# A change to a kernel

A Trainium2 kernel in raw Bass. Each change is traced through the code before it is run; then its result is given, and at the end why.

## The inputs

From the reference program:

~~~python
kernel_name = 'mk_gnn_resnorm_d1_gnn_r8_849a8b'
_drawn_inputs = setup_inputs
def setup_inputs(seed: int=0):
    np.random.seed(seed)
    _w = jnp.asarray
    def _rec_inputs():
        import jax
        import jax.numpy as jnp
        _gk = jax.random.key(seed)
        x = -0.0005121 + 1.001 * jax.random.normal(jax.random.fold_in(_gk, 1), (12500, 32), jnp.float32)
        src = jax.random.randint(jax.random.fold_in(_gk, 2), (400000,), 0, 12500, jnp.int32)
        dst = jax.random.randint(jax.random.fold_in(_gk, 3), (400000,), 0, 12500, jnp.int32)
        _o = jnp.argsort(dst, stable=True)
        src = src[_o]
        dst = dst[_o]
        edge_attr_32 = -9.77346e-05 + 0.999888 * jax.random.normal(jax.random.fold_in(_gk, 12), (400000, 32), jnp.float32)
        return (x, src, dst, edge_attr_32)
    x, src, dst, edge_attr_32 = _rec_inputs()
    def _L0_gnn_setup():
        import jax, jax.numpy as jnp
        import numpy as np
        N_NODES = 12500
        N_EDGES = 200000
        D = 32
        key = jax.random.key(seed)
        k1, k2, k3, k4, k5 = jax.random.split(key, 5)
        node_inputs = jax.random.normal(k1, (N_NODES, D), dtype=jnp.float32)
        edge_inputs = jax.random.normal(k2, (N_EDGES, D), dtype=jnp.float32)
        src = jax.random.randint(k3, (N_EDGES,), 0, N_NODES, dtype=jnp.int32)
        dst = jax.random.randint(k4, (N_EDGES,), 0, N_NODES, dtype=jnp.int32)
        lim = 1.0 / np.sqrt(D)
        W = jax.random.uniform(k5, (D, D), minval=-lim, maxval=lim, dtype=jnp.float32)
        b = jnp.zeros((D,), dtype=jnp.float32)
        eps = jnp.zeros((1,), dtype=jnp.float32)
        return {'node_inputs': node_inputs, 'edge_inputs': edge_inputs, 'src': src, 'dst': dst, 'W': W, 'b': b, 'eps': eps}
    _L0_gnn_all = _L0_gnn_setup()
    _L0_gnn_in = {k: v for k, v in _L0_gnn_all.items() if k in ('W', 'b', 'eps')}
    del _L0_gnn_all
    return {'x': x, 'src': src, 'dst': dst, 'edge_attr_32': edge_attr_32, 'L0_gnn_W': _L0_gnn_in['W'], 'L0_gnn_b': _L0_gnn_in['b'], 'L0_gnn_eps': _L0_gnn_in['eps']}
def setup_inputs(seed=0):
    import zlib
    import numpy as np
    out = dict(_drawn_inputs(seed))
    spreads = {'L0_gnn_b': (0.0, 0.708)}
    factors = {}
    for name, (base, spread) in spreads.items():
        noise = np.random.default_rng([zlib.crc32(name.encode()), seed]).standard_normal(out[name].shape)
        drawn = base * np.exp(spread * noise) if base else spread * noise
        out[name] = jnp.asarray(drawn.astype(out[name].dtype))
    for name, factor in factors.items():
        out[name] = (out[name] * factor).astype(out[name].dtype)
    return out
~~~

## The kernel

This version passes the check below. Parts that the changes do not touch are left out, as marked.

~~~python
import concourse.bass as bass
from concourse import mybir
from collections import namedtuple
from contextlib import ExitStack
Step = namedtuple("Step", "s u inside turns")
P = 128
PARTS = 3
def gnn_kernel(nc, x, src, dst, edge, weight, bias, eps, out):
    F32, I32, BF16 = mybir.dt.float32, mybir.dt.int32, mybir.dt.bfloat16
    F16, U16 = mybir.dt.float16, mybir.dt.uint16
    ALU, ACT, AX = mybir.AluOpType, mybir.ActivationFunctionType, mybir.AxisListType
    NODES, D = x.shape
    EDGES = src.shape[0]
    LOOK = 7
    POOLED = 7
    TILES = LOOK + POOLED
    SHORT = EDGES // P % TILES
    BATCH, FIRST = P * TILES, P * SHORT
    ROWS = (EDGES - FIRST) // BATCH
    BATCHES = ROWS + 1
    RING = 4
    ROW = TILES * D
    EVEN = 32
    BUCKETS = EVEN
    SUBS = NODES // (P * EVEN)
    SPLIT = SUBS * P * EVEN
    REST = NODES - SPLIT
    KEPT = -(-REST // EVEN)
    HALF = P // 2
    CAP = HALF - KEPT
    SLOTS = BUCKETS * CAP
    COLS = P * LOOK
    SIDE = P // D
    GROUPS = EVEN // 2
    KEYS = GROUPS // SIDE
    BLOCKS = (SUBS + 1) * EVEN
    FOUND = SIDE * D
    FOUND_BANK = 512 // FOUND
    RUN = 2 * CAP
    DVE_SUBS = SUBS - 1
    DVE_KEYS = KEYS - 2
    WINDOW = 40
    WINDOWS = -(-NODES // WINDOW)
    PAD = NODES + WINDOW
    FOUND_PARTS = PARTS * D
    SPANS = 2
    SUMS = SPANS * D
    CLEARS = 4
    EARLY = 8
    HEAD, FROM, TO = 4, -3, ROWS + 3
    ROUNDS = (ROWS - 3 - HEAD) // RING
    TAIL = HEAD + ROUNDS * RING
    NP = 125
# ... lines 54 to 58 left out
    ZRING = 4
# ... lines 60 to 73 left out
    dst_first = dst[0:FIRST].rearrange("(p j) -> p j", j=SHORT)
# ... lines 75 to 78 left out
    HALF_ROWS = [(0, 0, P), (1, P, ROWS)]
    looked_rows = src[FIRST:].rearrange("(b e) -> b e", e=BATCH)[:, P * POOLED:BATCH]
    dst_rows_v = dst[FIRST:].rearrange("(b e) -> b e", e=BATCH)
# ... lines 82 to 84 left out
    with ctx:
        def sb(name, shape, dt=F32):
            return ctx.enter_context(nc.sbuf_tensor(name, shape, dt))
        def ps(name, cols=512):
            return ctx.enter_context(nc.psum_tensor(name, [P, cols], F32))
        def sem(name):
            return ctx.enter_context(nc.semaphore(name))
# ... lines 92 to 96 left out
        xparts = sb("xparts", [P, BLOCKS, PARTS, D], BF16)
        oh1_store = sb("oh1", [P, SUBS * EVEN * D * 2], BF16)
# ... lines 99 to 112 stand in the diff
        slot_row = sb("slot_row", [BUCKETS, 2, CAP], F16)
# ... lines 114 to 119 stand in the diff
        src_f = sb("src_f", [P, 2, COLS])
        src_sb = sb("src_sb", [P, ROWS, LOOK], I32)
        bits_store = sb("bits", [P, 64, LOOK], I32)
        dst_rows = sb("dst_rows", [P, 2, BATCH], I32)
        dst_first_sb = sb("dst_first_sb", [P, SHORT + 1], I32)
# ... lines 125 to 127 left out
        iota = sb("iota", [P, P], F16)
        lane_blocks = sb("lane_blocks", [P, KEYS, P], F16)
        kept_rows = sb("kept_rows", [P, HALF], BF16)
# ... lines 131 to 133 left out
        before = sb("before", [P, P], F16)
        ones = sb("ones", [P, P], F16)
# ... lines 136 to 140 left out
        bias_row = sb("bias_row", [1, SIDE, D])
# ... lines 142 to 145 left out
        scale = sb("scale", [P, 1])
        w_rep = sb("w_rep", [D, P])
# ... lines 148 to 151 left out
        rel_min = sb("rel_min", [P, 1])
        bad = sb("bad", [P, 1])
# ... lines 154 to 156 left out
        far = sb("far", [P, TILES])
        passes_done = sb("passes_done", [1, 1])
# ... lines 159 to 165 stand in the diff
        oh1 = oh1_store[:, 0:SUBS * SLOTS].rearrange("p (j c) -> p j c", j=SUBS)
        x_stage = oh1_store[:, :].bitcast(F32).rearrange("p (c f) -> p c f", f=D)
        kept_stage = slots[0:KEPT, :, :].rearrange("p s c -> p (s c)").bitcast(F32)[:, 0:EVEN * D].rearrange("p (b f) -> p b f", f=D)
        x_sb = aggX[0:NP, 0:NT * P].rearrange("p (t c) -> p t c", c=P)
        y_sb = xparts[0:NP, :, :, :].rearrange("p b n f -> p (b n f)").bitcast(F32)[:, 0:NT * P].rearrange("p (t c) -> p t c", c=P)
        src_rows = oh2[:, :, :].rearrange("p b c -> p (b c)").bitcast(I32).rearrange("p (h c) -> p h c", h=2)
        rel_rows = src_f[:, :, :].rearrange("p h c -> p (h c)").bitcast(F16).rearrange("p (h c) -> p h c", h=2)
        keys_i = keys[:, :, :].rearrange("p s c -> p (s c)").bitcast(I32)
        iota_i = keys_i[:, 0:P]
        lanes_i = keys_i[:, P:P + KEYS]
        lane_bits = keys_i[:, P + KEYS:P + KEYS + 2]
        xT = [found[:, 0:512], found[:, 512:1024]]
        zT = l1
        z = [found[:, 0:512], found[:, 512:1024], ranks, win]
        zT_sb = msg
# ... lines 181 to 187 stand in the diff
        index_loaded = [sem(f"index_loaded{s}") for s in range(RING)]
        edges_loaded = [sem(f"edges_loaded{s}") for s in range(RING)]
# ... lines 190 to 196 left out
        ob_ready = sem("ob_ready")
        ranks_ready = sem("ranks_ready")
        counts_ready = sem("counts_ready")
        rank_ready = sem("rank_ready")
# ... lines 201 to 207 stand in the diff
        key_written = sem("key_written")
        slots_loaded = [sem(f"slots_loaded{s}") for s in range(2)]
# ... lines 210 to 213 left out
        keys_squared = sem("keys_squared")
        oh2_act_ready = sem("oh2_act_ready")
        l1_ready = sem("l1_ready")
        table_ready = sem("table_ready")
        oh2_ready = sem("oh2_ready")
        blocks_looked = sem("blocks_looked")
        mask_ready = sem("mask_ready")
# ... lines 221 to 231 left out
        dst_loaded = sem("dst_loaded")
        dst_first_loaded = sem("dst_first_loaded")
# ... lines 234 to 239 left out
        weights_loaded = sem("weights_loaded")
        small_loaded = sem("small_loaded")
# ... lines 242 to 283 left out
        def has(st, ahead, count):
            return st.inside or 0 <= st.s + ahead < count
        def slot_of(st, ahead, n):
            return (st.u + ahead) % n
# ... lines 288 to 295 left out
        def wait_count(eng, semaphore, count):
            if not (isinstance(count, int) and count <= 0):
                eng.wait_ge(semaphore, count)
# ... lines 299 to 306 left out
        def of_row(store, row):
            return store[:, bass.ds(row, 1), :].rearrange("p o t -> p (o t)")
        def each(values, tiles, n):
            return values.rearrange("p (t o) -> p t o", o=1).to_broadcast([P, tiles, n])
        def count_up(store, tiles, n):
            return store[:, 0:n].rearrange("p (o c) -> p o c", o=1).to_broadcast([P, tiles, n])
        def lanes_of(b, times, n):
            return lane_blocks[:, b:b + 1, 0:n].to_broadcast([P, times, n])
        def win_sums(g):
# ... lines 316 to 322 stand in the diff
        def turned_nodes(k):
            return found[:, (k % 2) * 512:(k % 2 + 1) * 512].rearrange("p (t b) -> p t b", t=2)
# ... lines 325 to 333 left out
        def take_nodes(copy, eng, k):
            eng.wait_ge(nodes_turned, k + 1)
            copy(rel[:, 0:ROWS, 2 * k:2 * k + 2].rearrange("p b t -> p t b"), turned_nodes(k)[:, :, 0:ROWS]).then_inc(nodes_taken[k % 2], 1)
# ... lines 337 to 339 left out
        def _(sp):
            for h, b0, b1 in HALF_ROWS:
                sp.dma_start(src_rows[0:b1 - b0, h, :], looked_rows[b0:b1, :]).then_inc(src_loaded[h], 16)
# ... lines 343 to 353 stand in the diff
                    sp.wait_ge(rows_gathered[slot], gathered(slot, use - 1))
                    sp.dma_start(index[slot][:, :], one(src_pooled, st.s + 3)).then_inc(index_loaded[slot], 16)
            def load_edges(st):
                if has(st, 3, BATCHES):
                    b, slot = st.s + 3, slot_of(st, 3, RING)
                    if not (isinstance(b, int) and b < RING):
                        sp.wait_ge(relu_ready, b - RING + 1)
                    if isinstance(b, int) and b == 0:
                        sp.dma_start(msg[0][:, 0:SHORT * D], edge_first).then_inc(edges_loaded[0], 16)
# ... lines 363 to 365 left out
            def spread_keys(st):
                if has(st, 2, ROWS):
                    r, two, four = st.s + 2, slot_of(st, 2, 2), slot_of(st, 2, RING)
                    sp.wait_ge(key_ready, r + 1)
                    sp.dma_start(key_dram[four].rearrange("(p t) -> p t", t=LOOK), key[:, two, :]).then_inc(key_written, 16)
            def spread_slots(st):
                if has(st, 2, ROWS):
                    r, two, four = st.s + 2, slot_of(st, 2, 2), slot_of(st, 2, RING)
                    sp.wait_ge(slots_copied, r + 1)
                    sp.dma_start(slot_dram[four].rearrange("(b c) -> b c", c=CAP), slot_row[:, two, :]).then_inc(slots_written, 16)
                    sp.wait_ge(key_written, (r + 1) * 16)
                    sp.dma_start(keys[:, four, :], key_dram[four:four + 1, :].to_broadcast([P, COLS])).then_inc(keys_loaded[four], 16)
# ... lines 378 to 380 left out
                    sp.dma_start(slots[:, two, :], slot_dram[four:four + 1, :].to_broadcast([P, SLOTS])).then_inc(slots_loaded[two], 16)
            def step(st):
# ... lines 383 to 390 stand in the diff
            reach = sp.value_load(far_flag[0:1, 0:1], min_val=0, max_val=P * 3)
            with sp.If(reach >= 1):
                sp.wait_ge(far_added, 1)
                sp.dma_start(far_index[:, 0:SHORT], src_first).then_inc(far_loaded, 16)
                sp.dma_start(far_dst[:, 0:SHORT], dst_first).then_inc(far_loaded, 16)
                sp.dma_start(msg[0][:, 0:SHORT * D], edge_first).then_inc(far_loaded, 16)
# ... lines 397 to 437 left out
        def _(dve):
            own_steps = [0]
            def own(ins):
                own_steps[0] += 1
                ins.then_inc(setup_step, 1)
                dve.wait_ge(setup_step, own_steps[0])
            nc.vector.memset(kept_stage, 0.0).then_inc(stage_cleared, 1)
            nc.vector.memset(zeros[:, :], 0.0).then_inc(zeros_ready, 1)
            nc.vector.memset(ones[:, :].bitcast(U16), 0x3C00)
            nc.vector.memset(one_row[:, :], 1.0)
# ... lines 448 to 454 stand in the diff
            nc.vector.tensor_copy(rank_iota, iota_i[:, 0:CAP])
            nc.vector.tensor_copy(win_iota, iota_i[:, 0:WINDOW])
            own(nc.vector.tensor_copy(lanes[:, :], lanes_i))
            own(nc.vector.tensor_scalar(lane_bits[:, 1:2], lanes_i[:, 0:1], D - 1, None, ALU.bitwise_and))
            own(nc.vector.tensor_copy(lane_feature[:, :], lane_bits[:, 1:2]))
            nc.vector.tensor_scalar(fold[:, :], iota_i[:, 0:D], lane_feature[:, 0:1], None, ALU.is_equal)
            nc.vector.tensor_copy(lane_blocks[:, :, :], lanes[:, :].rearrange("p (b o) -> p b o", o=1).to_broadcast([P, KEYS, P]))
# ... lines 462 to 465 left out
            nc.vector.tensor_scalar(ident[:, :], iota_i, lanes[:, 0:1], None, ALU.is_equal).then_inc(ident_ready, 1)
            dve.wait_ge(ident_ready, 1)
            def describe(some):
                n, count = src_sb[:, some, :], some.stop - some.start
# ... lines 470 to 472 left out
                own(nc.vector.tensor_tensor(bucket[:, some, :], bucket[:, some, :], t, ALU.max))
                own(nc.vector.tensor_scalar(t, n, EVEN.bit_length() - 1, None, ALU.logical_shift_right))
                nc.vector.tensor_copy(place[:, some, :], t)
                own(nc.vector.scalar_tensor_tensor(key_base[:, some, :], t, float(SUBS * P), t, ALU.is_ge, ALU.mult))
                own(nc.vector.tensor_scalar(key_base[:, some, :], key_base[:, some, :], float(CAP - SUBS * P), 0.0, ALU.add, ALU.max))
                own(nc.vector.tensor_scalar(t, n, EVEN - SIDE, 4, ALU.bitwise_and, ALU.logical_shift_left))
# ... lines 479 to 484 stand in the diff
                    last = nc.vector.tensor_copy(src_sb[:, some, tiles].rearrange("p b t -> p t b"), turned_sources(k)[:, 0:tiles.stop - tiles.start, some])
                return last
            dve.wait_ge(sources_turned, 2)
            own(take_sources(slice(0, EARLY)))
            describe(slice(0, EARLY))
            def split_x():
# ... lines 491 to 495 left out
                for g, (stage, parts) in enumerate(groups):
                    dve.wait_ge(x_mid, g + 1)
                    done = nc.vector.tensor_tensor(parts[:, :, 2, :], stage, parts[:, :, 1, :], ALU.subtract)
                done.then_inc(xparts_ready, 1)
            def prepare_weights():
# ... lines 501 to 511 left out
                for i in range(NEAR):
                    at = slice(i * D, (i + 1) * D)
                    done = nc.vector.scalar_tensor_tensor(wx[at, at], wb[at, :], scale[at, 0:1], ident_c[at, :], ALU.mult, ALU.add)
                done.then_inc(wb_ready, 1)
            def place_nodes():
                dve.wait_ge(dst_loaded, 32)
                for h, b0, b1 in HALF_ROWS:
                    for g in range(SPANS):
                        last = nc.vector.tensor_copy(base_col[0:b1 - b0, h, g:g + 1], dst_rows[0:b1 - b0, h, g * P * POOLED:g * P * POOLED + 1])
                own(last)
                for h, b0, b1 in HALF_ROWS:
                    for g, n in (0, P * POOLED), (P * POOLED, P * LOOK):
                        nc.vector.tensor_scalar(rel_rows[0:b1 - b0, h, g:g + n], dst_rows[0:b1 - b0, h, g:g + n],
                                                base_col[0:b1 - b0, h, (g > 0):(g > 0) + 1], None, ALU.subtract).then_inc(nodes_ready, 1)
                dve.wait_ge(dst_first_loaded, 32)
                own(nc.vector.tensor_copy(base_first[:, :], dst_first_sb[:, SHORT:SHORT + 1]))
                nc.vector.tensor_scalar(rel[:, ROWS, 0:SHORT], dst_first_sb[:, 0:SHORT], base_first[:, 0:1], None, ALU.subtract)
# ... lines 529 to 531 left out
                for g in range(SPANS):
                    nc.vector.tensor_copy(base_row[:, g, 0:ROWS], win[0:1, g * ROWS:(g + 1) * ROWS])
# ... lines 534 to 540 stand in the diff
                    wait_count(dve, products_ready, r)
                    nc.vector.tensor_tensor(ob[:, :, :], count_up(rank_iota, LOOK, BUCKETS), each(of_row(bucket, r), LOOK, BUCKETS),
                                            ALU.is_equal).then_inc(ob_ready, 1)
            def count_before(st):
                if has(st, 2, ROWS):
# ... lines 546 to 558 stand in the diff
                    wait_count(dve, slots_ready, r)
                    nc.vector.tensor_tensor(placed[:, :, :], ob[:, :, :], each(of_row(place, r), LOOK, BUCKETS), ALU.mult).then_inc(products_ready, 1)
            def give_key(st):
# ... lines 562 to 584 stand in the diff
                    r, four = st.s, slot_of(st, 0, RING)
                    if b == 0:
                        if isinstance(r, int) and r == 0:
                            dve.wait_ge(sources_cast, 2)
                        dve.wait_ge(keys_loaded[four], uses(st, 0) * 16 + 16)
# ... lines 590 to 605 stand in the diff
                    two = slot_of(st, -1, 2)
                    nc.vector.copy_predicated(picked[:, :, :], mask[:, two, :, k:k + 1].bitcast(U16).to_broadcast([P, LOOK, D]),
                                              found[:, 0:LOOK * FOUND].rearrange("p (t s f) -> p t s f", t=LOOK, s=SIDE)[:, :, k, :]).then_inc(picked_ready, 1)
            def after_pick(st, k):
                if has(st, -1, ROWS):
                    dve.wait_ge(picked_ready, (st.s - 1) * SIDE + (k + 1))
            def add_rows(st):
                if has(st, 0, BATCHES):
                    m, slot, use = st.s, slot_of(st, 0, RING), uses(st, 0)
# ... lines 615 to 620 stand in the diff
                        done.then_inc(sums_ready, 1)
            def add_looked(st):
                if has(st, -1, ROWS):
                    slot = slot_of(st, 0, RING)
                    looked = slice(POOLED * D, ROW)
                    after_pick(st, SIDE - 1)
                    nc.vector.tensor_tensor(msg[slot][:, looked], picked[:, :, :].rearrange("p t f -> p (t f)"), msg[slot][:, looked], ALU.add).then_inc(sums_ready, 1)
            def mark(which, n):
                return nc.vector.tensor_tensor(onehots[:, 0:n, :], count_up(win_iota, n, WINDOW), each(which, n, WINDOW), ALU.is_equal)
            def mark_batch(st):
                if has(st, 0, BATCHES):
# ... lines 632 to 634 left out
                    mark(of_row(rel, row_of(m))[:, 0:n], n).then_inc(onehot_ready, 1)
            def add_window(st, g):
                if has(st, -2, BATCHES):
                    m = st.s - 2
                    count = m - g
# ... lines 640 to 646 left out
                    wait_count(dve, win_added[g], count)
                    at = aggX[g * D:(g + 1) * D, bass.ds(base, WINDOW)]
                    nc.vector.tensor_tensor(at, at, win_sums(g), ALU.add).then_inc(win_added[g], 1)
            def step(st):
                add_window(st, 0)
                add_window(st, 1)
# ... lines 653 to 677 stand in the diff
                        take_sources(slice(EARLY, ROWS)).then_inc(sources_taken, 1)
                        dve.wait_ge(sources_taken, 1)
                        split_x()
                        prepare_weights()
                    if st.s == FROM + 2:
                        place_nodes()
                    if 0 <= st.s < HEAD:
                        count = -(-(ROWS - EARLY) // HEAD)
                        describe(slice(EARLY + st.s * count, min(EARLY + (st.s + 1) * count, ROWS)))
                    if st.s == ROWS:
                        find_far()
# ... lines 689 to 695 stand in the diff
            dve.wait_ge(bad_summed, 1)
            nc.vector.tensor_copy(far_flag[:, :], ranks[0:1, 0:1]).then_inc(flag_ready, 1)
            dve.wait_ge(flag_ready, 1)
            reach = dve.value_load(far_flag[0:1, 0:1], min_val=0, max_val=P * 3)
            with dve.If(reach >= 1):
                nc.vector.memset(aggX[0:SUMS, :], 0.0).then_inc(far_added, 1)
                def add_far(b, n, gathered):
# ... lines 703 to 705 left out
                    nc.vector.tensor_tensor(msg[0][:, 0:n * D], far_rows[:, 0:n * D], msg[0][:, 0:n * D], ALU.add).then_inc(far_sums, 1)
                    nc.vector.tensor_copy(far_n, far_dst[:, 0:n]).then_inc(far_step, 1)
                    with dve.Fori(0, WINDOWS) as w:
# ... lines 709 to 714 left out
                        at = aggX[0:len(spans_of(n)) * D, bass.ds(w * WINDOW, WINDOW)]
# ... lines 716 to 721 left out
            for k in range(len(ROUNDS_OUT) + 1):
                if k < len(ROUNDS_OUT):
                    t0, per = ROUNDS_OUT[k]
                    dve.wait_ge(sq_ready, k + 1)
                    nc.vector.tensor_reduce(var[:, t0 * NEAR:(t0 + per) * NEAR], nodes_of(sq_of(k)), AX.X, ALU.add).then_inc(var_ready, 1)
                if k >= 1:
# ... lines 728 to 732 left out
                    nc.vector.tensor_tensor(nodes_of(y_sb[:, t0:t0 + per, :].rearrange("p t c -> p (t c)")), nodes_of(z_of(k - 1)),
                                            rstd[:, t].rearrange("p (n o) -> p n o", o=1).to_broadcast([NP, per * NEAR, D]),
                                            ALU.mult).then_inc(out_ready, 1)
        @block.scalar
        def _(act):
            for j in range(SUBS):
                act.dma_start(x_stage[:, j * EVEN:(j + 1) * EVEN, :].rearrange("p b f -> p (b f)"), x_even[j]).then_inc(stage_loaded[j], 16)
            act.wait_ge(stage_cleared, 1)
            act.dma_start(kept_stage[0:KEPT - 1, :, :].rearrange("p b f -> p (b f)"),
# ... lines 742 to 751 stand in the diff
            def round_x(part, done):
                for j in range(SUBS):
# ... lines 754 to 757 left out
                    nc.scalar.copy(xparts[:, j * EVEN:(j + 1) * EVEN, part, :], x_stage[:, j * EVEN:(j + 1) * EVEN, :]).then_inc(done, 1)
                if part == 0:
                    act.wait_ge(stage_loaded[SUBS], 32)
                else:
                    act.wait_ge(x_rest, SUBS + 1)
                nc.scalar.copy(xparts[0:KEPT, SUBS * EVEN:BLOCKS, part, :], kept_stage).then_inc(done, 1)
            round_x(0, x_high)
            def turn_x():
                for k, (t0, n) in enumerate(ROUNDS_OUT):
                    act.wait_ge(xT_ready, k + 1)
                    nc.scalar.copy(x_turned[:, t0:t0 + n, :].rearrange("c t p -> c (t p)"), xT_round(k)).then_inc(x_copied, 1)
            def clear_sums(k):
                if k == 0:
                    act.wait_ge(zeros_ready, 1)
# ... lines 772 to 784 stand in the diff
                    wait_count(act, slots_written, (r - 1) * 16)
                    act.wait_ge(slots_ready, r + 1)
                    nc.scalar.copy(slot_row[:, two, :], slot_ps).then_inc(slots_copied, 1)
            def relu(st):
                if has(st, 0, BATCHES):
                    m, slot = st.s, slot_of(st, 0, RING)
# ... lines 791 to 794 left out
            def square_slots(st):
                if has(st, 1, ROWS):
                    r, two = st.s + 1, slot_of(st, 1, 2)
                    act.wait_ge(slots_loaded[two], pair_uses(st, 1) * 16 + 16)
                    wait_count(act, l1_ready, r * KEYS)
                    if isinstance(r, int) and r == 0:
                        act.wait_ge(xparts_ready, 1)
                    nc.scalar.activation(oh1[:, DVE_SUBS, :], slots[:, two, :], ACT.Square,
                                         bias=minus_lanes[:, DVE_SUBS:DVE_SUBS + 1]).then_inc(slots_squared, 1)
            def mark_slots(st):
                if has(st, 1, ROWS):
                    act.wait_ge(slots_squared, st.s + 2)
                    at = oh1[:, DVE_SUBS, :]
                    nc.scalar.activation(at, at, ACT.Relu, scale=-2.0, bias=1.0).then_inc(oh1_act_ready, 1)
            def square_keys(st, b):
                if has(st, 0, ROWS):
                    r, four = st.s, slot_of(st, 0, RING)
                    if b == DVE_KEYS:
                        if isinstance(r, int) and r == 0:
                            act.wait_ge(sources_cast, 2)
# ... lines 815 to 824 stand in the diff
                    for k in range(1, TILES // 2, 2):
# ... lines 826 to 835 stand in the diff
                mark_slots(st)
                if not st.inside:
                    if st.s == FROM + 1:
                        round_x(1, x_mid)
                        turn_x()
                    if FROM + 2 <= st.s < FROM + 2 + CLEARS // 2:
# ... lines 842 to 873 left out
        def _(pe):
# ... lines 875 to 882 left out
            def turn_x():
                pe.wait_ge(x_loaded, 16)
                for k, (t0, n) in enumerate(ROUNDS_OUT):
                    if k >= 2:
                        pe.wait_ge(x_copied, k - 1)
                    for i in range(n):
                        last = nc.tensor.transpose(xT_round(k)[:, i * NP:(i + 1) * NP], x_sb[:, t0 + i, :], ident[0:NP, 0:NP])
                    last.then_inc(xT_ready, 1)
            def turn_nodes():
                pe.wait_ge(nodes_ready, 2 * SPANS)
                pe.wait_ge(x_copied, len(ROUNDS_OUT))
                for k in range(TILES // 2):
                    if k >= 2:
                        pe.wait_ge(nodes_taken[k % 2], k // 2)
                    for t in range(2):
                        j = 2 * k + t
                        at = j if j < POOLED else j - POOLED
                        for h, b0, b1 in HALF_ROWS:
                            span = rel_rows[0:b1 - b0, h, :].rearrange("b (g p t) -> b g t p", g=SPANS, t=LOOK)[:, j // POOLED, at, :]
                            last = nc.tensor.matmul(turned_nodes(k)[:, t, b0:b1], span, ident_half[0:b1 - b0, 0:b1 - b0], start=True, stop=True)
                    last.then_inc(nodes_turned, 1)
                pe.wait_ge(wb_ready, 1)
                for g in range(SPANS):
                    for h, b0, b1 in HALF_ROWS:
                        last = nc.tensor.matmul(win[0:1, g * ROWS + b0:g * ROWS + b1], base_col[0:b1 - b0, h, g:g + 1], ident[0:b1 - b0, 0:b1 - b0], start=True, stop=True)
                last.then_inc(bases_spread, 1)
                for h in range(2):
                    pe.wait_ge(nodes_taken[h], (TILES // 2 + 1 - h) // 2)
            def prepare_weights():
                pe.wait_ge(weights_loaded, 16 * (P // D))
                nc.tensor.matmul(win[:, 0:D], w_rep[:, :], ident[0:D, 0:D], start=True, stop=True).then_inc(w_ready, 1)
                pe.wait_ge(bias_ready, 1)
                nc.tensor.matmul(win[:, D:D + 1], bias_row[:, :, :].rearrange("o r f -> o (r f)"), one_row[:, 0:1], start=True, stop=True).then_inc(w_ready, 1)
            def place_kept():
                pe.wait_ge(xparts_ready, 1)
# ... lines 918 to 925 stand in the diff
                    pe.wait_ge(oh1_ready, r + 1)
# ... lines 927 to 939 stand in the diff
            def look_in_table(st, b):
                if has(st, 0, ROWS):
                    r = st.s
                    if b == 0:
                        wait_count(pe, picked_ready, r * SIDE)
# ... lines 945 to 958 stand in the diff
            def sum_tiles(n):
                for g, tiles in enumerate(spans_of(n)):
                    for j in tiles:
                        last = nc.tensor.matmul(win_sums(g), relus[:, j, :], onehots[:, j, :], start=(j == tiles.start), stop=(j == tiles.stop - 1))
                return last
# ... lines 964 to 973 left out
            def count_ranks(st):
                if has(st, 3, ROWS):
                    r = st.s + 3
# ... lines 977 to 985 stand in the diff
                    r = st.s + 2
                    pe.wait_ge(placed_ready, r + 1)
                    wait_count(pe, slots_copied, r)
                    for t in range(LOOK):
                        last = nc.tensor.matmul(slot_ps, placed[:, t, :], in_slot[:, t, :], start=(t == 0), stop=(t == LOOK - 1))
                    last.then_inc(slots_ready, 1)
# ... lines 992 to 1008 left out
            nc.tensor.matmul(ranks[0:1, 0:1], bad[:, :], one_col[:, :], start=True, stop=True).then_inc(bad_summed, 1)
            pe.wait_ge(flag_ready, 1)
            reach = pe.value_load(far_flag[0:1, 0:1], min_val=0, max_val=P * 3)
            with pe.If(reach >= 1):
# ... lines 1013 to 1018 left out
                sum_far(0, SHORT)
                with pe.Fori(0, ROWS) as row:
                    sum_far(row + 1, TILES)
# ... lines 1022 to 1028 stand in the diff
            for k in range(len(ROUNDS_OUT) + 1):
                if k < len(ROUNDS_OUT):
# ... lines 1031 to 1034 left out
                    for i in range(NEAR):
                        last = nc.tensor.matmul(zT[k % ZRING][i * D:(i + 1) * D, 0:per * NP], wb[0:SUMS, :], aggX_v[:, i, t0:t0 + per, :],
                                                start=False, stop=True, skip_group_check=True)
                    last.then_inc(zT_ready, 1)
                if k >= 1:
# ... lines 1040 to 1043 left out
                    for i in range(per):
                        last = nc.tensor.transpose(z[(k - 1) % ZRING][0:NP, i * P:(i + 1) * P], zT_sb[(k - 1) % ZRING][:, i * NP:(i + 1) * NP], ident[:, :])
# ... lines 1046 to 1059 left out
~~~

## The check

Each version is built for the chip and then run in the instruction-level simulator with its race detector on. The run must end, and the outputs must be finite and agree with the reference within bounds. A version can fail by a data race, a semaphore race, a deadlock, NaN or inf, wrong values, a read of memory that it has not written, or a refusal by the build. The simulator fills memory that was never written with NaN and refuses most reads of bytes that still belong to an earlier tile.

## Change 1, to the kernel above

~~~diff
--- before.py
+++ after.py
@@ -99,14 +99,13 @@
         oh2 = sb("oh2", [P, KEYS, COLS], BF16)
         slots = sb("slots", [P, 2, SLOTS], F16)
         keys = sb("keys", [P, RING, COLS], F16)
-        table = sb("table", [P, PARTS, GROUPS, D], BF16)
+        table = sb("table", [P, KEYS, PARTS * FOUND], BF16)
         bucket = sb("bucket", [P, ROWS, LOOK], F16)
         place = sb("place", [P, ROWS, LOOK], F16)
         key_base = sb("key_base", [P, ROWS, LOOK], F16)
         ob = sb("ob", [P, LOOK, BUCKETS], F16)
         counts = sb("counts", [P, LOOK, BUCKETS], F16)
         rank = sb("rank", [P, LOOK], F16)
-        rank_max = sb("rank_max", [P, LOOK], F16)
         key = sb("key", [P, 2, LOOK], F16)
         in_slot = sb("in_slot", [P, LOOK, CAP], F16)
         placed = sb("placed", [P, LOOK, BUCKETS], F16)
@@ -114,6 +113,8 @@
         mask = sb("mask", [P, 2, LOOK, SIDE], F16)
         picked = sb("picked", [P, LOOK, D])
         side = sb("side", [P, ROWS, LOOK], F16)
+        twins = sb("twins", [P, ROWS, LOOK], F16)
+        alike = sb("alike", [P, 64, LOOK], F16)
         lane_feature = sb("lane_feature", [P, 1])
         fold = sb("fold", [P, D])
         rel = sb("rel", [P, BATCHES, TILES], F16)
@@ -159,7 +160,8 @@
         lneps = sb("lneps", [NP, 1])
         var = sb("var", [NP, NT * NEAR])
         rstd = sb("rstd", [NP, NT * NEAR])
-        l1 = [ps(f"l1_{k}") for k in range(KEYS)]
+        l1_all = ps("l1", KEYS * 512)
+        l1 = [l1_all[:, k * 512:(k + 1) * 512] for k in range(KEYS)]
         found = ps("found", 2 * 512)
         ranks = ps("ranks")
         win = ps("win")
@@ -181,7 +183,7 @@
         sq_v = oh1_store[:, :].bitcast(F32)
         rows = [rows_all[:, s * POOLED * D:(s + 1) * POOLED * D] for s in range(RING)]
         far_rows = rows_all[:, 0:ROW]
-        rank_ps = ranks[:, 0:LOOK * BUCKETS].rearrange("p (t b) -> p t b", b=BUCKETS)
+        rank_ps = ranks[:, 0:BUCKETS]
         slot_ps = ranks[0:BUCKETS, 384:384 + CAP]
         rank_iota = ranks[:, 448:448 + CAP]
         win_iota = win[:, 512 - WINDOW:512]
@@ -201,7 +203,7 @@
         key_ready = sem("key_ready")
         products_ready = sem("products_ready")
         placed_ready = sem("placed_ready")
-        top_ready = sem("top_ready")
+        place_ready = sem("place_ready")
         slots_ready = sem("slots_ready")
         slots_copied = sem("slots_copied")
         slots_written = sem("slots_written")
@@ -316,7 +318,7 @@
             return win[g * D:(g + 1) * D, 0:WINDOW]
         def l1_of(g):
             k = g % SIDE
-            return l1[g // SIDE][:, k * FOUND_PARTS:(k + 1) * FOUND_PARTS]
+            return l1[g // SIDE][:, 0:PARTS * FOUND].rearrange("p (n c) -> p n c", n=PARTS)[:, :, k * D:(k + 1) * D]
         aggX_v = aggX[0:SUMS, 0:NODES].rearrange("f (t p i) -> f i t p", p=NP, i=NEAR)
         def turned_sources(k):
             return l1[k][:, :].rearrange("p (t b) -> p t b", t=2)
@@ -343,11 +345,14 @@
             sp.dma_start(index[0][:, 0:SHORT], src_first).then_inc(index_loaded[0], 16)
             for b in range(1, RING):
                 sp.dma_start(index[b][:, :], src_pooled[b - 1]).then_inc(index_loaded[b], 16)
-            def load_nodes():
-                for h, b0, b1 in HALF_ROWS:
-                    sp.dma_start(dst_rows[0:b1 - b0, h, :], dst_rows_v[b0:b1, :]).then_inc(dst_loaded, 16)
-                sp.dma_start(dst_first_sb[:, 0:SHORT], dst_first).then_inc(dst_first_loaded, 16)
-                sp.dma_start(dst_first_sb[:, SHORT:SHORT + 1], dst[0:1].rearrange("(a b) -> a b", a=1).to_broadcast([P, 1])).then_inc(dst_first_loaded, 16)
+            for h, b0, b1 in HALF_ROWS:
+                sp.dma_start(dst_rows[0:b1 - b0, h, :], dst_rows_v[b0:b1, :]).then_inc(dst_loaded, 16)
+            sp.dma_start(dst_first_sb[:, 0:SHORT], dst_first).then_inc(dst_first_loaded, 16)
+            sp.dma_start(dst_first_sb[:, SHORT:SHORT + 1], dst[0:1].rearrange("(a b) -> a b", a=1).to_broadcast([P, 1])).then_inc(dst_first_loaded, 16)
+            for r in range(P // D):
+                sp.dma_start(w_rep[:, r * D:(r + 1) * D], weight).then_inc(weights_loaded, 16)
+            sp.dma_start(scale[:, :], eps.rearrange("(a b) -> a b", a=1).to_broadcast([P, 1])).then_inc(small_loaded, 16)
+            sp.dma_start(bias_row[:, :, :], bias.rearrange("(a o f) -> a o f", a=1, o=1).to_broadcast([1, SIDE, D])).then_inc(small_loaded, 16)
             def load_index(st):
                 if has(st, 4, BATCHES) and not (isinstance(st.s, int) and st.s + 4 < RING):
                     slot, use = slot_of(st, 4, RING), uses(st, 4)
@@ -383,8 +388,6 @@
                 spread_keys(st)
                 load_edges(st)
                 spread_slots(st)
-                if not st.inside and st.s == FROM + 1:
-                    load_nodes()
                 load_index(st)
             steps(sp, step)
             sp.wait_ge(flag_ready, 1)
@@ -448,7 +451,6 @@
             nc.vector.memset(one_col[:, :], 1.0)
             nc.vector.memset(lneps[:, :], LN_EPS)
             nc.vector.memset(wx[:, :], 0.0)
-            nc.vector.memset(rank_max[:, :].bitcast(U16), 0)
             nc.vector.memset(rel[:, ROWS, :].bitcast(U16), 0).then_inc(ones_ready, 1)
             dve.wait_ge(iota_ready, 2)
             nc.vector.tensor_copy(iota[:, :], iota_i)
@@ -479,6 +481,12 @@
                 own(nc.vector.tensor_tensor(key_base[:, some, :], key_base[:, some, :], t, ALU.add))
                 own(nc.vector.tensor_scalar(t, n, SIDE - 1, None, ALU.bitwise_and))
                 own(nc.vector.tensor_copy(side[:, some, :], t))
+                own(nc.vector.memset(twins[:, some, :].bitcast(U16), 0))
+                for d in range(1, LOOK):
+                    own(nc.vector.tensor_tensor(alike[:, 0:count, d:], bucket[:, some, d:], bucket[:, some, 0:LOOK - d], ALU.is_equal))
+                    own(nc.vector.tensor_tensor(twins[:, some, d:], twins[:, some, d:], alike[:, 0:count, d:], ALU.add))
+                own(nc.vector.scalar_tensor_tensor(twins[:, some, :], bucket[:, some, :], float(BUCKETS), twins[:, some, :], ALU.is_lt, ALU.mult))
+                own(nc.vector.tensor_tensor(key_base[:, some, :], key_base[:, some, :], twins[:, some, :], ALU.add))
             def take_sources(some):
                 for k in range((LOOK + 1) // 2):
                     tiles = slice(2 * k, min(2 * k + 2, LOOK))
@@ -534,7 +542,9 @@
                 own(nc.vector.tensor_copy(base_row[:, 0, ROWS:BATCHES], dst_first_sb[0:1, SHORT:SHORT + 1]))
             def find_far():
                 nc.vector.tensor_reduce(rel_max[:, :], rel[:, :, :], AX.XY, ALU.max)
-                own(nc.vector.tensor_reduce(rel_min[:, :], rel[:, :, :], AX.XY, ALU.min))
+                nc.vector.tensor_reduce(rel_min[:, :], rel[:, :, :], AX.XY, ALU.min)
+                dve.wait_ge(place_ready, ROWS)
+                own(nc.vector.tensor_reduce(bad[:, :], bucket[:, :, :], AX.XY, ALU.max))
             def mark_buckets(st):
                 if has(st, 3, ROWS):
                     r = st.s + 3
@@ -546,13 +556,19 @@
                     r = st.s + 2
                     dve.wait_ge(ob_ready, r + 1)
                     dve.wait_ge(ranks_ready, r + 1)
-                    nc.vector.tensor_tensor(counts[:, :, :], ob[:, :, :], rank_ps, ALU.mult).then_inc(counts_ready, 1)
+                    nc.vector.tensor_tensor(counts[:, :, :], ob[:, :, :], rank_ps.rearrange("p (o b) -> p o b", o=1).to_broadcast([P, LOOK, BUCKETS]),
+                                            ALU.mult).then_inc(counts_ready, 1)
             def find_rank(st):
                 if has(st, 2, ROWS):
                     r = st.s + 2
                     dve.wait_ge(counts_ready, r + 1)
                     with nc.allow_low_precision(reason="whole numbers up to 1024"):
                         nc.vector.tensor_reduce(rank[:, :], counts[:, :, :], AX.X, ALU.add).then_inc(rank_ready, 1)
+            def count_twins(st):
+                if has(st, 2, ROWS):
+                    r = st.s + 2
+                    dve.wait_ge(rank_ready, r + 1)
+                    nc.vector.tensor_tensor(of_row(bucket, r), rank[:, :], of_row(twins, r), ALU.add).then_inc(place_ready, 1)
             def place_sources(st):
                 if has(st, 2, ROWS):
                     r = st.s + 2
@@ -562,23 +578,22 @@
                 if has(st, 2, ROWS):
                     r = st.s + 2
                     wait_count(dve, key_written, (r - 1) * 16)
-                    dve.wait_ge(rank_ready, r + 1)
                     nc.vector.tensor_tensor(key[:, slot_of(st, 2, 2), :], rank[:, :], of_row(key_base, r), ALU.add).then_inc(key_ready, 1)
             def give_slots(st):
                 if has(st, 2, ROWS):
-                    nc.vector.tensor_tensor(in_slot[:, :, :], count_up(rank_iota, LOOK, CAP), each(rank[:, :], LOOK, CAP), ALU.is_equal).then_inc(placed_ready, 1)
-            def top_rank(st):
-                if has(st, 1, ROWS):
-                    nc.vector.tensor_tensor(rank_max[:, :], rank_max[:, :], rank[:, :], ALU.max).then_inc(top_ready, 1)
-            def mark_slots(st, j):
+                    r = st.s + 2
+                    dve.wait_ge(place_ready, r + 1)
+                    nc.vector.tensor_tensor(in_slot[:, :, :], count_up(rank_iota, LOOK, CAP), each(of_row(bucket, r), LOOK, CAP), ALU.is_equal).then_inc(placed_ready, 1)
+            def mark_slots(st, j, h):
                 if has(st, 1, ROWS):
                     r, two = st.s + 1, slot_of(st, 1, 2)
-                    if j == 0:
+                    if j == 0 and h == 0:
                         dve.wait_ge(slots_loaded[two], pair_uses(st, 1) * 16 + 16)
                         wait_count(dve, l1_ready, r * KEYS)
-                    done = nc.vector.tensor_tensor(oh1[:, j, :].rearrange("p (b c) -> p b c", c=RUN), slots[:, two, :].rearrange("p (b c) -> p b c", c=RUN),
-                                                   lanes_of(j, SLOTS // RUN, RUN), ALU.is_equal)
-                    if j == DVE_SUBS - 1:
+                    at = slice(h * SLOTS // 2, (h + 1) * SLOTS // 2)
+                    done = nc.vector.tensor_tensor(oh1[:, j, at].rearrange("p (b c) -> p b c", c=RUN), slots[:, two, at].rearrange("p (b c) -> p b c", c=RUN),
+                                                   lanes_of(j, SLOTS // RUN // 2, RUN), ALU.is_equal)
+                    if j == DVE_SUBS - 1 and h == 1:
                         done.then_inc(oh1_ready, 1)
             def mark_keys(st, b):
                 if has(st, 0, ROWS):
@@ -590,16 +605,14 @@
                     wait_count(dve, blocks_looked, (r - 1) * KEYS + (b + 1))
                     nc.vector.tensor_tensor(oh2[:, b, :].rearrange("p (o c) -> p o c", c=P), keys[:, four, :].rearrange("p (o c) -> p o c", c=P),
                                             lanes_of(b, LOOK, P), ALU.is_equal).then_inc(oh2_ready, 1)
-            def mark_sides(st, k):
-                if k == 0 and has(st, -1, ROWS):
+            def wait_looked(st):
+                if has(st, -1, ROWS):
                     dve.wait_ge(sums_ready, st.s)
-                    dve.wait_ge(mask_ready, st.s * 2)
+                    dve.wait_ge(mask_ready, st.s)
                     dve.wait_ge(blocks_looked, st.s * KEYS)
+            def mark_sides(st):
                 if has(st, 0, ROWS):
-                    r, two = st.s, slot_of(st, 0, 2)
-                    some = (slice(0, LOOK // 2), slice(LOOK // 2, LOOK))[k]
-                    n = some.stop - some.start
-                    nc.vector.tensor_tensor(mask[:, two, some, :], count_up(iota, n, SIDE), each(of_row(side, r)[:, some], n, SIDE),
+                    nc.vector.tensor_tensor(mask[:, slot_of(st, 0, 2), :, :], count_up(iota, LOOK, SIDE), each(of_row(side, st.s), LOOK, SIDE),
                                             ALU.is_equal).then_inc(mask_ready, 1)
             def pick(st, k):
                 if has(st, -1, ROWS):
@@ -615,6 +628,7 @@
                     first = isinstance(m, int) and m == 0
                     dve.wait_ge(rows_gathered[slot], gathered(slot, use))
                     dve.wait_ge(edges_loaded[slot], edges_in(slot, use))
+                    wait_looked(st)
                     got = slice(0, (SHORT if first else POOLED) * D)
                     done = nc.vector.tensor_tensor(msg[slot][:, got], rows[slot][:, got], msg[slot][:, got], ALU.add)
                     if first:
@@ -653,25 +667,25 @@
                 for b in range(DVE_KEYS):
                     mark_keys(st, b)
                 add_rows(st)
-                mark_sides(st, 0)
                 pick(st, 0)
                 after_pick(st, 0)
-                top_rank(st)
+                mark_sides(st)
                 pick(st, 1)
                 after_pick(st, 1)
-                mark_sides(st, 1)
+                count_before(st)
                 pick(st, 2)
                 after_pick(st, 2)
-                count_before(st)
+                find_rank(st)
                 pick(st, 3)
-                find_rank(st)
                 add_looked(st)
+                count_twins(st)
                 place_sources(st)
                 give_key(st)
+                give_slots(st)
                 mark_buckets(st)
-                give_slots(st)
                 for j in range(DVE_SUBS):
-                    mark_slots(st, j)
+                    for h in range(2):
+                        mark_slots(st, j, h)
                 mark_batch(st)
                 if not st.inside:
                     if st.s == FROM + 1:
@@ -689,7 +703,6 @@
             steps(dve, step)
             dve.wait_ge(win_added[0], BATCHES)
             dve.wait_ge(win_added[1], ROWS)
-            own(nc.vector.tensor_reduce(bad[:, :], rank_max[:, :], AX.X, ALU.max))
             own(nc.vector.tensor_scalar(bad[:, :], bad[:, :], float(CAP), None, ALU.is_ge))
             own(nc.vector.scalar_tensor_tensor(bad[:, :], rel_max[:, :], float(WINDOW), bad[:, :], ALU.is_ge, ALU.add))
             nc.vector.scalar_tensor_tensor(bad[:, :], rel_min[:, :], 0.0, bad[:, :], ALU.is_lt, ALU.add).then_inc(bad_ready, 1)
@@ -742,10 +755,6 @@
                           x[SPLIT:NODES - REST % EVEN, :].rearrange("(p b) f -> p (b f)", b=EVEN)).then_inc(stage_loaded[SUBS], 16)
             act.dma_start(kept_stage[KEPT - 1:KEPT, 0:REST % EVEN, :], x[NODES - REST % EVEN:NODES, :].rearrange("(o b) f -> o b f", o=1)).then_inc(stage_loaded[SUBS], 16)
             act.dma_start(x_sb, x_v).then_inc(x_loaded, 16)
-            for r in range(P // D):
-                act.dma_start(w_rep[:, r * D:(r + 1) * D], weight).then_inc(weights_loaded, 16)
-            act.dma_start(scale[:, :], eps.rearrange("(a b) -> a b", a=1).to_broadcast([P, 1])).then_inc(small_loaded, 16)
-            act.dma_start(bias_row[:, :, :], bias.rearrange("(a o f) -> a o f", a=1, o=1).to_broadcast([1, SIDE, D])).then_inc(small_loaded, 16)
             for h, b0, b1 in HALF_ROWS:
                 act.wait_ge(src_loaded[h], 16)
                 nc.scalar.copy(src_f[0:b1 - b0, h, :], src_rows[0:b1 - b0, h, :]).then_inc(sources_cast, 1)
@@ -772,13 +781,12 @@
                     act.wait_ge(xT_ready, len(ROUNDS_OUT))
                 n = PAD // CLEARS
                 nc.scalar.copy(aggX[0:SUMS, k * n:(k + 1) * n], zeros[0:SUMS, :].to_broadcast([SUMS, n])).then_inc(aggX_cleared, 1)
-            def fill_table(st, k):
+            def fill_table(st, h):
                 if has(st, 0, ROWS):
-                    r = st.s
-                    act.wait_ge(l1_ready, r * KEYS + (k + 1))
-                    wait_count(act, blocks_looked, (r - 1) * KEYS + (k + 1))
-                    nc.scalar.copy(table[:, :, k * SIDE:(k + 1) * SIDE, :].rearrange("p n g f -> p g n f"),
-                                   l1[k][:, 0:SIDE * FOUND_PARTS].rearrange("p (g n f) -> p g n f", g=SIDE, f=D)).then_inc(table_ready, 1)
+                    r, some = st.s, slice(h * KEYS // 2, (h + 1) * KEYS // 2)
+                    act.wait_ge(l1_ready, r * KEYS + some.stop)
+                    wait_count(act, blocks_looked, (r - 1) * KEYS + some.stop)
+                    nc.scalar.copy(table[:, some, :], l1_all[:, :].rearrange("p (k c) -> p k c", k=KEYS)[:, some, 0:PARTS * FOUND]).then_inc(table_ready, 1)
             def copy_slots(st):
                 if has(st, 2, ROWS):
                     r, two = st.s + 2, slot_of(st, 2, 2)
@@ -815,10 +823,10 @@
                         act.wait_ge(keys_loaded[four], uses(st, 0) * 16 + 16)
                     wait_count(act, blocks_looked, (r - 1) * KEYS + (b + 1))
                     nc.scalar.activation(oh2[:, b, :], keys[:, four, :], ACT.Square, bias=minus_lanes[:, b:b + 1]).then_inc(keys_squared, 1)
-            def mark_keys(st, b):
+            def mark_keys(st):
                 if has(st, 0, ROWS):
-                    act.wait_ge(keys_squared, st.s * (KEYS - DVE_KEYS) + (b - DVE_KEYS + 1))
-                    at = oh2[:, b, :]
+                    act.wait_ge(keys_squared, (st.s + 1) * (KEYS - DVE_KEYS))
+                    at = oh2[:, DVE_KEYS:KEYS, :]
                     nc.scalar.activation(at, at, ACT.Relu, scale=-2.0, bias=1.0).then_inc(oh2_act_ready, 1)
             def step(st):
                 if not st.inside and st.s == 0:
@@ -826,10 +834,9 @@
                         take_nodes(nc.scalar.copy, act, k)
                 for b in range(DVE_KEYS, KEYS):
                     square_keys(st, b)
-                for b in range(DVE_KEYS, KEYS):
-                    mark_keys(st, b)
-                for k in range(KEYS):
-                    fill_table(st, k)
+                for h in range(2):
+                    fill_table(st, h)
+                mark_keys(st)
                 relu(st)
                 copy_slots(st)
                 square_slots(st)
@@ -918,8 +925,8 @@
                 pe.wait_ge(sources_taken, 1)
                 for b in range(EVEN):
                     g, half = b // (2 * SIDE) * SIDE + b % SIDE, b // SIDE % 2
-                    nc.tensor.matmul(l1_of(g)[half * HALF:(half + 1) * HALF, :], kept_rows[0:KEPT, :],
-                                     xparts[0:KEPT, SUBS * EVEN + b, :, :].rearrange("p n f -> p (n f)"), start=True, stop=True)
+                    nc.tensor.matmul(l1_of(g)[half * HALF:(half + 1) * HALF, :, :], kept_rows[0:KEPT, :],
+                                     xparts[0:KEPT, SUBS * EVEN + b, :, :], start=True, stop=True)
             def look_in_buckets(st):
                 if has(st, 0, ROWS):
                     r = st.s
@@ -927,13 +934,13 @@
                     pe.wait_ge(oh1_act_ready, (r + 1) * (SUBS - DVE_SUBS))
                     for g in range(GROUPS):
                         if g % SIDE == 0:
-                            wait_count(pe, table_ready, (r - 1) * KEYS + g // SIDE + 1)
+                            wait_count(pe, table_ready, (r - 1) * 2 + g // SIDE * 2 // KEYS + 1)
                         for j in range(SUBS):
                             for half in range(2):
                                 b = g // SIDE * 2 * SIDE + half * SIDE + g % SIDE
                                 last = nc.tensor.matmul(
-                                    l1_of(g)[half * HALF:half * HALF + CAP, :], oh1[:, j, b * CAP:(b + 1) * CAP],
-                                    xparts[:, j * EVEN + b, :, :].rearrange("p n f -> p (n f)"),
+                                    l1_of(g)[half * HALF:half * HALF + CAP, :, :], oh1[:, j, b * CAP:(b + 1) * CAP],
+                                    xparts[:, j * EVEN + b, :, :],
                                     start=(j == 0), stop=(j == SUBS - 1))
                         if g % SIDE == SIDE - 1:
                             last.then_inc(l1_ready, 1)
@@ -945,14 +952,14 @@
                     if b < DVE_KEYS:
                         pe.wait_ge(oh2_ready, r * DVE_KEYS + (b + 1))
                     else:
-                        pe.wait_ge(oh2_act_ready, r * (KEYS - DVE_KEYS) + (b - DVE_KEYS + 1))
-                    pe.wait_ge(table_ready, r * KEYS + (b + 1))
+                        pe.wait_ge(oh2_act_ready, r + 1)
+                    pe.wait_ge(table_ready, r * 2 + b * 2 // KEYS + 1)
                     marks = oh2[:, b, :].rearrange("p (e t) -> p t e", t=LOOK)
                     for t in range(LOOK):
                         for n in range(PARTS):
                             last = nc.tensor.matmul(
                                 found[:, t * FOUND:(t + 1) * FOUND], marks[:, t, :],
-                                table[:, n, b * SIDE:(b + 1) * SIDE, :].rearrange("p g f -> p (g f)"),
+                                table[:, b, n * FOUND:(n + 1) * FOUND],
                                 start=(b == 0 and n == 0 and t % FOUND_BANK == 0), stop=(b == KEYS - 1 and n == PARTS - 1),
                                 skip_group_check=True)
                     last.then_inc(blocks_looked, 1)
@@ -977,9 +984,8 @@
                     pe.wait_ge(ob_ready, r + 1)
                     wait_count(pe, counts_ready, r)
                     wait_count(pe, slots_copied, r)
-                    nc.tensor.matmul(rank_ps, before[:, :], ob[:, :, :], start=True, stop=False)
-                    for d in range(1, LOOK):
-                        last = nc.tensor.matmul(rank_ps[:, d:LOOK, :], ones[:, :], ob[:, 0:LOOK - d, :], start=False, stop=(d == LOOK - 1))
+                    for t in range(LOOK):
+                        last = nc.tensor.matmul(rank_ps, before[:, :], ob[:, t, :], start=(t == 0), stop=(t == LOOK - 1))
                     last.then_inc(ranks_ready, 1)
             def fill_slots(st):
                 if has(st, 2, ROWS):
@@ -1022,7 +1028,7 @@
             def x_term(k):
                 t0, per = ROUNDS_OUT[k]
                 nc.tensor.matmul(zT[k % ZRING][:, 0:per * NP], wx[:, :], x_turned[:, t0:t0 + per, :], start=True, stop=False, skip_group_check=True)
-            pe.wait_ge(table_ready, ROWS * KEYS)
+            pe.wait_ge(table_ready, ROWS * 2)
             for k in range(ZRING):
                 x_term(k)
             pe.wait_ge(agg_ready, 1)
~~~

### Trace

1. The hunks in order.
 - `table` is reshaped to [P, KEYS, 384]; `rank_max` goes; `twins` and `alike` arrive.
 - `l1` becomes four slices of one PSUM tensor; `rank_ps` shrinks to `ranks[:, 0:BUCKETS]`; `top_ready` gives way to `place_ready`; `l1_of` is strided.
 - Destination, weight, eps and bias DMAs move to the start of the SP stream.
 - `describe` builds `twins` and adds them to `key_base`; `find_far` reduces `bucket`.
 - `count_before` broadcasts; `count_twins` overwrites a row of `bucket`; `give_slots` reads that row.
 - `mark_slots` is halved; `mark_sides` is one instruction; its waits go to `wait_looked`.
 - The DVE step is reordered, with `give_slots` now in front of `mark_buckets`.
 - ACT fills the table in two copies and marks both keys in one instruction.
 - PE changes its `table_ready` and `oh2_act_ready` counts, layouts and `count_ranks`.

2. Constants: SHORT=3, ROWS=223, BATCHES=224, SUBS=3, CAP=57, SLOTS=1824, RUN=114, KEYS=4, SIDE=4, FOUND=128, DVE_KEYS=2. PSUM uses l1 4 banks, found 2, ranks 1, win 1, so 8. SBUF grows by 223*7*2=3122 for `twins` and 896 for `alike`, less 14; the total cannot be formed from the printed lines.

3. Does the new layout agree between PE and ACT? `l1_of(g)` writes columns n*128+k*32+f in bank g//4, at most 384 of 512. `fill_table` copies columns 0:384 of two banks into `table[:, some, :]`. `look_in_table` reads `table[:, b, n*FOUND:(n+1)*FOUND]`, that is (side, feature). It matches `found` as (t s f). Groups in one `l1` bank that share quadrants are run one after another, so a `start=True`, which clears bits only in the quadrants it writes, hurts no open group. The values hold.

4. Table counts. `fill_table(h)` waits `l1_ready` 4r+2 or 4r+4. PE before overwriting bank k waits 2(r-1)+k*2//4+1: for r=0 that is -1, -1, 0, 0, skipped; for r=1 it is 1, 1, 2, 2; for r=222 it is 443, 443, 444, 444. The reader waits 2r+1 for b=0,1 and 2r+2 for b=2,3. `table` reuse waits `blocks_looked` 4(r-1)+2 or +4. The final wait is 446, exactly two per row.

5. `mark_keys` on ACT waits `keys_squared` 2(s+1), both squares, and increments once; PE waits r+1. It sits after `fill_table`, which needs row r-1 looked and the buckets of row r. The buckets need slot marks from the preceding step, not `oh2` of row r. No cycle appears.

6. `wait_looked` at step s asks `sums_ready`≥s, `mask_ready`≥s, `blocks_looked`≥4s. At s=1: sums 1 came from the first batch, mask 1 from row 0, blocks 4 from PE row 0. At s=223 `add_rows` still runs since BATCHES=224, so the picks of row 222 keep their wait. `mark_sides` at s writes slot s%2, last read by picks of row s-2; `after_pick(st, 0)` waits beyond all of them. It closes.

7. Ranks. PE sums `before` times every tile: edges of the same bucket on lower partitions. `twins` adds earlier tiles of the same partition, for d=1..6, and `is_lt` BUCKETS zeroes the kept nodes. Key is rank + `key_base` with twins; slot place is rank + twins. They agree. `describe` handles at most 54 rows, below the 64 of `alike`.

8. Is a `bucket` row overwritten too early? `count_twins` at step s writes row s+2, whose `mark_buckets` ran at s-1 and whose `ob_ready` was waited for. Rows 8 and up are described by step 3 at the latest, each slice ahead of use: row 8 is used at step 5. `find_far` waits `place_ready` 223. Correct.

9. `mark_slots` halves: 912 columns = 8 runs of 114, `SLOTS // RUN // 2` = 8; the increment stands on the last half. The moved DMAs write `dst_rows`, `dst_first_sb`, `w_rep`, `scale` and `bias_row`, separate buffers; waits of 32 and 64 ask for the full totals.

10. The reorder of `give_slots` and `mark_buckets`. Both read `rank_iota = ranks[:, 448:448 + CAP]`, in PSUM bank `ranks`, all quadrants. `slot_ps` is `ranks[0:BUCKETS, 384:384 + CAP]`, same bank, quadrant 0. PE's `fill_slots` waits `placed_ready` r+1 and `slots_copied` r, then writes `slot_ps`. In the old order `mark_buckets` (row s+3) was issued before `give_slots` (row s+2), and the DVE queue is strict FIFO, so the increment of `placed_ready` stood behind both reads. Now the increment comes first and `mark_buckets` reads the bank afterwards.

11. Does another wait close this? At s=10, `give_slots` raises `placed_ready` to 13. PE may then run `fill_slots` row 12. DVE goes on to `mark_buckets` row 13, which waits only `products_ready` 13, a DVE count. `ob_ready` 14 is waited by `count_ranks` row 13. Could `count_ranks` stand before `fill_slots` in PE's step? It waits `slots_copied` 13, which needs `fill_slots` row 12, so it stands after. `slots_copied` 12 in `fill_slots` concerns the preceding row. The PE step order is left out, so a wait on `onehot_ready` ahead of `fill_slots` cannot be ruled out, but no printed line orders the pair.

12. The same gap extends to ACT: `copy_slots` reads `slot_ps` after `slots_ready` 13, with nothing tying it behind `mark_buckets` row 13. The Trainium skill's PSUM page says two engines on one bank and quadrant at the same time collide, disjoint columns and reads included, and asks for semaphores by bank. The columns 384:441 and 448:480 are disjoint, which does not help.

13. Weighing: layouts, counts, ranks and step counts close. The one access left open is the `rank_iota` read in `mark_buckets`, against PE's write of `slot_ps` and ACT's read of it, repeated row after row. No fault certain on every schedule ranks above it. The forecast is a PSUM bank conflict reported as a data race, with doubt from the hidden PE order.

Verdict before the run: it fails with a data race (chance of passing: 42 in 100).

### Result

The version failed with a data race.

~~~text
PsumBankConflict: PSUM bank conflict (core 0): PE WRITE(ranks) and the earlier DVE READ(ranks) both use PSUM bank 6, partitions 0-31, and nothing orders them: the earlier instruction is DVE instruction #59 and engine PE is only synchronized with DVE instructions through #58.
Prior Instruction I-859 : DVE TensorTensor wait:S[products_ready]>=1 out=[dt.float16@ob_set:[[224, 128], [1, 224]]] in=[dt.float32@ranks_set+448:[[512, 128], [0, 7], [1, 32]], dt.float16@bucket_set+7:[[1561, 128], [1, 7], [0, 32]]] op=AluOpType.is_equal  update:S[ob_ready]++1
Current Instruction I-2903 :  PE Matmult wait:S[placed_ready]>=1 out=[dt.float32@ranks_set+384:[[512, 32], [1, 57]]] in=[dt.float16@in_slot_set:[[399, 128], [1, 57]], dt.float16@placed_set:[[224, 128], [1, 32]]] start_tensor_calc=True stop_tensor_calc=False tile_size=(128, 32) tile_position=(0, 0) 
~~~

## Trying a fix

Steps 10 and 11 found this: DVE #59, `wait:S[products_ready]>=1`, is `mark_buckets` for row 1 (`bucket_set+7`); PE's I-2903, waiting `placed_ready` 1, is the first `fill_slots` matmul. The swapped calls let `give_slots` signal early; `mark_buckets` must precede that signal again.

~~~diff
--- before.py
+++ after.py
@@ -682,6 +682,6 @@
                 place_sources(st)
                 give_key(st)
+                mark_buckets(st)
                 give_slots(st)
-                mark_buckets(st)
                 for j in range(DVE_SUBS):
                     for h in range(2):
~~~

With `mark_buckets` issued first, the `placed_ready` increment that PE awaits stands behind both DVE reads of `rank_iota`; ACT's `copy_slots` follows through `slots_ready`. `mark_buckets` needs only `products_ready` from the earlier `place_sources` and touches a different `bucket` row from `count_twins`, so no wait cycle or count change arises. The remaining risk is a later fault this early stop hid, in the new table layout, the twins or the left-out PE order; passing is likelier. Chance of passing: 83 in 100.

The patched version passed the check.

The run confirms that issuing `mark_buckets` before `give_slots` cures the reported fault, and no later one showed; the patched version was not run on a chip. The order it adds is only the one needed. It gives up the early `placed_ready`, so `fill_slots` can no longer overlap the `mark_buckets` read. The rest of the change stands and passed as a whole; no hunk of it was tested alone.

## Why change 1 failed

The deciding rule is from the Trainium skill's PSUM page: guard by bank and quadrant, not by address. Before the change, the `placed_ready` increment stood behind the `mark_buckets` read on the in-order DVE queue, so one wait covered both reads of `rank_iota`. On a chip the page describes PSUM_COLLISION, wrong read data and status 1004 when the two accesses overlap, so harm is possible there; not run.

The trace in hindsight. The forecast was right, and steps 10 and 11 decided it with the reported pair. The result settles the doubt about the hidden PE order: nothing there orders the pair.

Step 12 says of ACT's `copy_slots`: "nothing tying it behind `mark_buckets` row 13". Both ACT and DVE are readers there; the skill page counts that as a collision too, so the claim stands on the printed lines and the message does not test it. In the patched version `slots_ready` ties that read as well.

Step 2 left the SBUF total open; the patched version, with the same buffers, built and passed, which settles it.

To carry over. When two instructions on one in-order queue are swapped and the one that signals another engine moves ahead, list every PSUM bank and quadrant that the other still touches: the old increment may have been its only guard, even for disjoint columns.
